# A change to a kernel

A Trainium2 kernel in raw Bass. Each change is traced through the code before it is run; then its result is given, and at the end why.

## The inputs

From the reference program:

~~~python
kernel_name = 'mk_perceiver_d1_seqx_r8_e1b402'
~~~

The reference program's inputs, by name, type and shape:

~~~text
x: float32 [4, 128, 128]
ctx_1024: float32 [4, 2048, 128]
fside_BxSxS2_0: float32 [4, 128, 2048]
mask_Bx1x1xS2_ff0: float32 [4, 1, 1, 2048]
L0_xattn_Wq: float32 [4, 128, 16, 64]
L0_xattn_Wk: float32 [4, 128, 16, 64]
L0_xattn_Wv: float32 [4, 128, 16, 64]
L0_xattn_Wo: float32 [4, 16, 64, 128]
L0_xattn_Wth: float32 [4, 1, 32]
L0_xattn_bth: float32 [4, 32]
L0_xattn_Wto: float32 [4, 32, 1]
L0_xattn_bto: float32 [4, 1]
L0_xattn_Wf1: float32 [4, 128, 512]
L0_xattn_bf1: float32 [4, 512]
L0_xattn_Wf2: float32 [4, 512, 128]
L0_xattn_bf2: float32 [4, 128]
L0_attn_Wq: float32 [16, 128, 8]
L0_attn_bq: float32 [16, 8]
L0_attn_Wk: float32 [16, 128, 8]
L0_attn_bk: float32 [16, 8]
L0_attn_Wv: float32 [16, 128, 8]
L0_attn_bv: float32 [16, 8]
L0_attn_Wo: float32 [128, 128]
L0_attn_bo: float32 [128]
L0_ffn_gate_w: float32 [8, 128]
L0_ffn_w1: float32 [8, 128, 512]
L0_ffn_b1: float32 [8, 512]
L0_ffn_w2: float32 [8, 512, 128]
L0_ffn_b2: float32 [8, 128]
~~~

## The kernel

This version passes the check below. Parts that the changes do not touch are left out, as marked.

~~~python
from contextlib import ExitStack
# ... lines 2 to 7 stand in the diff
B, F, D = 4, 128, 128
T = 2048
L, NH, HD = 4, 16, 64
K = 32
FILT = 512
NB = T // 128
# ... lines 14 to 19 stand in the diff
NEG = -1.0e9
# ... lines 21 to 32 stand in the diff
def small_count(kind, s, slot, who="av"):
    def n(k, upto=99):
        return sum(1 for j, w in SMALL[k].items() if w in who and j <= upto)
    if kind == FIRST:
        return n(FIRST, slot)
    if kind == MID:
        return (s - 1) * n(MID) + (n(FIRST) + n(MID, slot))
    return n(FIRST) + (STEPS - 2) * n(MID) + n(LAST, slot)
def by_engine(kind, s, slot):
    own = [j for j in SMALL[kind] if j < slot]
    if own:
        j = max(own)
        return SMALL[kind][j], small_count(kind, s, j, SMALL[kind][j])
    if kind == FIRST:
        return None, 0
    w = SMALL[MID][15]
    return w, small_count(kind, s, -1, w)
def perceiver(nc, a, out):
    xq, xk, xv, xo = (a["L0_xattn_" + n] for n in ("Wq", "Wk", "Wv", "Wo"))
    score_dram = nc.dram_tensor("score_weights", (L, 128, NH, 128), F32, kind="Internal").ap()
    value_dram = nc.dram_tensor("value_weights", (L, 128, NH, 128), F32, kind="Internal").ap()
    x_dram = a["x"].rearrange("b f d -> f b d")
    ctx_dram = a["ctx_1024"].rearrange("b (k p) d -> b p k d", p=128)
    side_dram = a["fside_BxSxS2_0"]
    mask_dram = a["mask_Bx1x1xS2_ff0"].rearrange("b o n t -> (b o n) t")
# ... lines 58 to 71 stand in the diff
        rdev = sbuf(top, "rdev", [128, B])
        with ExitStack() as mem:
            cross_attention(nc, a, top, mem, sem, sbuf, psum, locals())
        with ExitStack() as mem:
            self_attention_and_experts(nc, a, out, top, mem, sem, sbuf, psum, locals())
def cross_attention(nc, a, top, mem, sem, sbuf, psum, g_):
    x_all, ident, ones, half = g_["x_all"], g_["ident"], g_["ones"], g_["half"]
# ... lines 79 to 88 stand in the diff
    bias_sum = sbuf(mem, "bias_sum", [128, T])
    unit = sbuf(mem, "unit", [128, 2, T])
    mask = sbuf(mem, "mask", [128, T])
    gw_all = sbuf(mem, "gw_all", [128, L * 4 * K])
    gw_act = sbuf(mem, "gw_act", [128, 2 * K])
    gw_dve = sbuf(mem, "gw_dve", [128, K])
    gw_pool = sbuf(mem, "gw_pool", [128, 1])
    x_t = sbuf(mem, "x_t", [128, 128])
# ... lines 97 to 103 stand in the diff
    mix_t = sbuf(mem, "mix_t", [128, 256])
    y_sum = sbuf(mem, "y_sum", [128, 128])
    x_mid = sbuf(mem, "x_mid", [128, 128])
    f_n = sbuf(mem, "f_n", [128, 128])
    f_t = sbuf(mem, "f_t", [128, 128])
    hid_t = sbuf(mem, "hid_t", [128, FILT])
# ... lines 110 to 122 left out
    ps_s = psum(mem, "ps_s", [128, T])
    ps_t = psum(mem, "ps_t", [128, 2, 512])
    ps_u = psum(mem, "ps_u", [128, 512])
    ps_m = psum(mem, "ps_m", [128, 512])
# ... lines 127 to 129 left out
    exp_ready = sem("exp_ready")
    turned = sem("turned")
    turned_out_a = sem("turned_out_a")
    turned_out_v = sem("turned_out_v")
    mixing = sem("mixing")
# ... lines 135 to 140 stand in the diff
    mom_ready = sem("mom_ready")
    sd_ready = sem("sd_ready")
    bto_here = sem("bto_here")
    dve_step = sem("dve_step")
    gw_act_ready, gw_dve_ready = sem("gw_act_ready"), sem("gw_dve_ready")
    w_score_in, w_value_in = sem("w_score_in"), sem("w_value_in")
    ctx_lo_in, ctx_hi_in, ffn_in = sem("ctx_lo_in"), sem("ctx_hi_in"), sem("ffn_in")
    def at(s, per, off):
        return s * per + off
    def steps(eng, body):
        body(FIRST, 0)
        with eng.Fori(1, STEPS - 1) as s:
            body(MID, s)
        body(LAST, STEPS - 1)
    def slots(kind):
        return range(LAST_SLOTS if kind == LAST else NH)
    block = mem.enter_context(nc.Block())
    @block.sync
    def _(sp):
        def body(kind, s):
            if kind != FIRST:
                sp.wait_ge(small, small_count(kind, s, -1))
                lay = snap(sp, (s - 1) // B)
                sp.dma_start(wf1[:, :], a["L0_xattn_Wf1"][bass.ds(lay, 1), :, :].rearrange("l d n -> d (l n)")).then_inc(ffn_in, 16)
                sp.dma_start(wf2[:, :, :], a["L0_xattn_Wf2"][bass.ds(lay, 1), :, :].rearrange("l (c p) d -> p (l c) d", p=128)).then_inc(ffn_in, 16)
                sp.dma_start(bf1[:, :], a["L0_xattn_bf1"][bass.ds(lay, 1), :]).then_inc(ffn_in, 16)
                sp.dma_start(bf2[:, :], a["L0_xattn_bf2"][bass.ds(lay, 1), :]).then_inc(ffn_in, 16)
            if kind == MID:
                sp.wait_ge(small, small_count(kind, s, 0))
                lay = snap(sp, (s + 1) // B)
                sp.dma_start(w_score[:, :, :], score_dram[bass.ds(lay, 1)].rearrange("l p n d -> p (l n) d")).then_inc(w_score_in, 16)
            if kind != LAST:
                sp.wait_ge(bias_added, at(s, K, K + 1))
                b2 = snap(sp, (s + 2) % B)
                sp.dma_start(mask[:, :], mask_dram[bass.ds(b2, 1), :].to_broadcast([128, T])).then_inc(mask_loaded, 16)
            if kind != FIRST:
                b0 = snap(sp, s % B)
                sp.wait_ge(mixing, at(s, NH, -1))
                sp.dma_start(ctx_n[:, 0:NB // 2, :], ctx_dram[bass.ds(b0, 1), :, 0:NB // 2, :].rearrange("b p k d -> p (b k) d")).then_inc(ctx_lo_in, 16)
                sp.wait_ge(mixing, at(s, NH, 0))
                sp.dma_start(ctx_n[:, NB // 2:NB, :], ctx_dram[bass.ds(b0, 1), :, NB // 2:NB, :].rearrange("b p k d -> p (b k) d")).then_inc(ctx_hi_in, 16)
                sp.wait_ge(small, small_count(kind, s, 3))
                lay = snap(sp, s // B)
                sp.dma_start(w_value[:, :, :], value_dram[bass.ds(lay, 1)].rearrange("l p n d -> p (l n) d")).then_inc(w_value_in, 16)
        steps(sp, body)
    @block.gpsimd
    def _(pool):
        def body(kind, s):
            if kind != LAST:
                n = 1 if kind == FIRST else at(s, 2, 0)
                pool.wait_ge(mom_ready, n)
                pool.tensor_tensor(sd[:, 0:1], mom[:, 0, 1:2], half[:, 0:1], ALU.pow).then_inc(sd_ready, 1)
                lay = snap(pool, ((s + 2) % STEPS) // B)
# ... lines 194 to 200 stand in the diff
                pool.tensor_tensor(sd[:, 1:2], mom[:, 1, 1:2], half[:, 0:1], ALU.pow).then_inc(sd_ready, 1)
            if kind == LAST:
                pool.wait_ge(mom_ready, 2 * s + 1)
                pool.tensor_tensor(sd[:, 1:2], mom[:, 1, 1:2], half[:, 0:1], ALU.pow).then_inc(sd_ready, 1)
        steps(pool, body)
    @block.tensor
    def _(pe):
        def take_small(kind, s, slot):
            who, n = by_engine(kind, s, slot)
            if who is not None:
# ... lines 211 to 226 stand in the diff
                pe.wait_ge(exp_ready, at(s, NH, j))
            first = kind == FIRST and j == 1
            if c == 0 and not first:
                pe.wait_ge(turned_out_a, at(s, 3 * NH, 3 * j - 3))
            if c == 1 and not first:
# ... lines 232 to 234 left out
            for i in range(4):
                k = 4 * c + i
                mm = pe.transpose(ps_t[:, c % 2, i * 128:(i + 1) * 128],
                                  probs[:, (j + 1) % 2, k * 128:(k + 1) * 128], ident[:, :])
            mm.then_inc(turned, 1)
        def mix(kind, s, j, i):
            lower = j % 2 == 1
            par = ((j - 3 if lower else j - 4) // 2) % 2
            if i == 0:
                head = j - 3 if lower else j - 4
                if lower:
                    pe.wait_ge(turned_out_a, at(s, 3 * NH, 3 * (head + 1) + 2))
                    if not (kind == FIRST and j == 3):
                        pe.wait_ge(mix_out, at(s, NH // 2, head // 2))
                    if kind != FIRST and j == 3:
                        pe.wait_ge(ctx_lo_in, at(s, 16, 0))
                else:
                    pe.wait_ge(turned_out_a, at(s, 3 * NH, 3 * (head + 2)))
                    pe.wait_ge(turned_out_v, at(s, NH, head + 2))
                    if kind != FIRST and j == 4:
                        pe.wait_ge(ctx_hi_in, at(s, 16, 0))
            for k in (2 * i, 2 * i + 1):
                k += 0 if lower else NB // 2
                mm = pe.matmul(ps_u[:, 0:256], ctx_n[:, k, :], probs_t[:, par, k * 256:(k + 1) * 256],
                               start=k == 0, stop=k == NB - 1)
            if i == 3:
                mm.then_inc(mixing, 1)
        def project(kind, s, j):
            head = j - 5
            pe.wait_ge(mix_out, at(s, NH // 2, head // 2 + 1))
            if kind != FIRST and j == 5:
                pe.wait_ge(w_value_in, at(s, 16, 0))
            for i in range(2):
                mm = pe.matmul(ps_m[:, i * 128:(i + 1) * 128], mix_t[:, i * 128:(i + 1) * 128],
                               w_value[:, (head + i) % NH, :], start=True, stop=True)
            mm.then_inc(small, 1)
        def queries(kind, s, j, group):
            if kind == MID and j == 4:
                pe.wait_ge(w_score_in, at(s, 16, 0))
            if j == 4:
                pe.wait_ge(small_out_v, small_count(kind, s, 2, "v"))
            for i in range(4):
                mm = pe.matmul(ps_m[:, i * 128:(i + 1) * 128], w_score[:, 4 * group + i, :], x_t[:, :],
                               start=True, stop=True)
            mm.then_inc(small, 1)
        def small_product(kind, s, j):
            if j not in SMALL[kind]:
# ... lines 282 to 285 left out
            elif j == 0:
                queries(kind, s, j, 3)
            elif j in (4, 8, 12):
                queries(kind, s, j, j // 4 - 1)
            elif j == 2:
                pe.wait_ge(xn_ready, at(s, 1, 1))
                pe.transpose(ps_m[:, 0:128], x_n[:, :], ident[:, :]).then_inc(small, 1)
            elif j in (6, 20):
                pe.wait_ge(fn_ready, s + (j == 20))
                pe.transpose(ps_m[:, 0:128], f_n[:, :], ident[:, :]).then_inc(small, 1)
            elif j in (10, 21):
                pe.wait_ge(ffn_in, at(s, 64, 0))
                pe.wait_ge(small_out_v, small_count(kind, s, 6 if j == 10 else 20, "v"))
                for c in range(FC):
                    o = ps_m[:, c * 128:(c + 1) * 128]
                    pe.matmul(o, wf1[:, c * 128:(c + 1) * 128], f_t[:, :], start=c == 0, stop=False,
                              skip_group_check=True)
                for c in range(FC):
                    mm = pe.matmul(ps_m[:, c * 128:(c + 1) * 128], bf1[0:1, c * 128:(c + 1) * 128], ones[0:1, :],
                                   start=False, stop=True, skip_group_check=True)
                mm.then_inc(small, 1)
            elif j in (14, 22):
                pe.wait_ge(small_out_a, small_count(kind, s, 10 if j == 14 else 21, "a"))
                for c in range(FC):
                    pe.matmul(ps_m[:, 0:128], hid_t[:, c * 128:(c + 1) * 128], wf2[:, c, :], start=c == 0, stop=False)
                pe.matmul(ps_m[:, 0:128], ones[0:1, :], bf2[0:1, :], start=False, stop=True).then_inc(small, 1)
        def body(kind, s):
            for j in slots(kind):
                if j < NH:
                    scores(kind, s, j)
                for i in range(4):
                    if (kind != FIRST or j >= 1) and j <= NH:
                        turn(kind, s, j, i)
                    if (kind != FIRST or j >= 3) and j <= NH + 2:
# ... lines 320 to 323 left out
    def _(act):
        def unit_of(kind, s, nxt, k):
            n = at(s, K, nxt * K + k)
            bcol = snap(act, ((s + nxt) % B) * T)
            act.activation(unit[:, k % 2, :], side[:, bass.ds(bcol, T)], ACT.Relu,
                           scale=gw_act[:, k:k + 1], bias=gw_act[:, K + k:K + k + 1]).then_inc(unit_ready, 1)
        def chunk_out(kind, s, j, c, extra=()):
# ... lines 331 to 333 left out
            dst = probs_t[:, ((j + 1) // 2 + 1) % 2, :].rearrange("p (k h f) -> p k h f", k=NB, h=2)
            act.activation(dst[:, 4 * c:4 * c + 4, (j + 1) % 2, :],
                           ps_t[:, c % 2, :].rearrange("p (k f) -> p k f", k=4), ACT.Copy).then_inc(turned_out_a, 1)
        def body(kind, s):
            for j in slots(kind):
                turning = (kind != FIRST or j >= 1) and j <= NH
                more = kind != LAST
                free = [(bias_added, at(s, K, K + 2 * j))] if more else []
                if turning:
                    chunk_out(kind, s, j, 0, free)
                elif free:
# ... lines 345 to 349 left out
                if more and j == NH - 1:
                    act.wait_ge(unit_ready, at(s, K, 2 * K))
                if j < NH:
                    act.wait_ge(max_ready, at(s, NH, j + 1))
                    act.activation(probs[:, j % 2, :], probs[:, j % 2, :], ACT.Exp, bias=negmax[:, j % 2:j % 2 + 1],
                                   accum_out=sums[:, j:j + 1]).then_inc(exp_ready, 1)
                if more and j == NH - 1:
                    lay = snap(act, ((s + 2) % STEPS) // B)
                    act.activation(gw_act[:, :], gw_all[:, bass.ds(lay * (4 * K), 2 * K)], ACT.Copy).then_inc(gw_act_ready, 1)
                free = [(bias_added, at(s, K, K + 2 * j + 1))] if more else []
                if more and j == NH - 1:
                    free.append((gw_act_ready, at(s, 1, 1)))
                if turning:
                    chunk_out(kind, s, j, 2, free)
                elif free:
# ... lines 365 to 378 stand in the diff
        steps(act, body)
    @block.vector
    def _(dve):
        TOTALS = 5 + 2 * 6, 5 + 2 * 8 + 4
        def body(kind, s):
            done = [0]
            total_first, total_mid = TOTALS
            def count():
                if kind == FIRST:
                    return done[0]
                if kind == MID:
                    return (s - 1) * total_mid + (total_first + done[0])
                return total_first + (STEPS - 2) * total_mid + done[0]
# ... lines 392 to 395 left out
            def settle():
                dve.wait_ge(dve_step, count())
            def normalise(w, src, dst, ready):
                chain(dve.tensor_scalar(rs[:, w:w + 1], sd[:, w:w + 1], NORM_EPS, None, ALU.add))
# ... lines 400 to 402 left out
                dve.tensor_scalar(dst[:, :], src[:, :], mom[:, w, 0:1], rs[:, w:w + 1],
                                  ALU.subtract, ALU.mult).then_inc(ready, 1)
            for j in slots(kind):
                if j < NH:
                    for h in range(2):
                        if h == 0 and not (kind == FIRST and j < 2):
                            dve.wait_ge(turned, at(s, 4 * NH, 4 * j - 4))
                        dve.wait_ge(scored, at(s, 2 * NH, 2 * j + 1 + h))
                        if h == 0 and not (kind == FIRST and j == 0):
                            dve.wait_ge(max_ready, at(s, NH, j))
                        if h == 0 and j == 0 and kind != FIRST:
# ... lines 414 to 420 stand in the diff
                                      ALU.max, ALU.mult).then_inc(max_ready, 1)
                if kind != LAST:
                    if j == 0:
                        lay = snap(dve, ((s + 1) % STEPS) // B)
                        chain(dve.tensor_scalar(gw_dve[:, :], gw_all[:, bass.ds(lay * (4 * K) + 2 * K, K)], 1.0, None,
                                                ALU.mult))
                        settle()
                    for k in (2 * j, 2 * j + 1):
                        dve.wait_ge(unit_ready, at(s, K, K + k + 1))
                        dve.wait_ge(bias_added, at(s, K, K + k))
                        if k == 0:
                            dve.wait_ge(mask_ready, at(s, 1, 2))
                        dve.scalar_tensor_tensor(out=(bias if k == K - 1 else bias_sum)[:, :], in0=unit[:, k % 2, :],
                                                 scalar=gw_dve[:, k:k + 1], in1=(mask if k == 0 else bias_sum)[:, :],
                                                 op0=ALU.mult, op1=ALU.add).then_inc(bias_added, 1)
                if kind != LAST and j == 0:
                    bn = snap(dve, ((s + 1) % B) * D)
                    chain(dve.tensor_scalar(x_now[:, :], x_all[:, :, :].rearrange("p b d -> p (b d)")[:, bass.ds(bn, D)],
                                            1.0, None, ALU.mult))
# ... lines 440 to 444 left out
                if (kind != LAST and j == 1) or (kind != FIRST and j == 5):
                    if j == 1:
                        dve.wait_ge(sd_ready, 1 if kind == FIRST else at(s, 2, 0))
                        normalise(0, x_now, x_n, xn_ready)
                    else:
                        dve.wait_ge(sd_ready, at(s, 2, 1) if kind == MID else 2 * s)
                        normalise(1, x_mid, f_n, fn_ready)
                if j in SMALL[kind] and SMALL[kind][j] == "v":
                    if j % 2 == 1 and j < 20:
# ... lines 454 to 457 left out
                        for i in range(2):
                            dve.wait_ge(small, small_count(kind, s, j))
                            src = ps_m[:, i * 128:(i + 1) * 128]
                            if head + i == 0:
                                ins = chain(dve.tensor_scalar(y_sum[:, :], src, rsum[:, 0:1], None, ALU.mult))
                            elif i == 0:
                                ins = chain(dve.scalar_tensor_tensor(out=y_sum[:, :], in0=src, scalar=rsum[:, 0:1],
                                                                     in1=y_sum[:, :], op0=ALU.mult, op1=ALU.add))
                            else:
                                dve.scalar_tensor_tensor(out=y_sum[:, :], in0=src, scalar=rsum[:, 1:2],
                                                         in1=y_sum[:, :], op0=ALU.mult, op1=ALU.add).then_inc(small_out_v, 1)
                            if i == 0:
                                settle()
                        dve.wait_ge(small_out_v, small_count(kind, s, j, "v"))
                        if j in (3, 19):
                            bp = snap(dve, ((s + (3 if j == 3 else 0)) % B) * D)
                            chain(dve.tensor_tensor(x_mid[:, :], x_all[:, :, :].rearrange("p b d -> p (b d)")[:, bass.ds(bp, D)],
                                                    y_sum[:, :], ALU.add))
# ... lines 476 to 478 left out
                            dve.memset(pace[:, 3:4], 0.0)
                            dve.bn_aggr(mom[:, 1, :], st[:, 1, :]).then_inc(mom_ready, 1)
                        if j == 19:
                            dve.wait_ge(sd_ready, 2 * s + 1)
# ... lines 483 to 489 stand in the diff
                            dve.tensor_tensor(x_all[:, :, :].rearrange("p b d -> p (b d)")[:, bass.ds(bp, D)],
                                              ps_m[:, 0:128], x_mid[:, :], ALU.add).then_inc(small_out_v, 1)
                if (kind != FIRST or j >= 1) and j <= NH:
                    dve.wait_ge(turned, at(s, 4 * NH, 4 * j))
                    dst = probs_t[:, ((j + 1) // 2 + 1) % 2, :].rearrange("p (k h f) -> p k h f", k=NB, h=2)
                    dve.tensor_copy(dst[:, 12:16, (j + 1) % 2, :],
                                    ps_t[:, 1, :].rearrange("p (k f) -> p k f", k=4)).then_inc(turned_out_v, 1)
            return done[0]
        assert body(FIRST, 0) == TOTALS[0]
        with dve.Fori(1, STEPS - 1) as s:
            assert body(MID, s) == TOTALS[1]
        body(LAST, STEPS - 1)
def prologue(nc, a, mem, sem, sbuf, psum, v):
    x_all, ident, ones, half = v["x_all"], v["ident"], v["ones"], v["half"]
    stats, moments, dev, rdev = v["stats"], v["moments"], v["dev"], v["rdev"]
    ctx_t, side, ctx_n, q_t, w_score, w_value = (v[n] for n in ("ctx_t", "side", "ctx_n", "q_t", "w_score", "w_value"))
    bias, bias_sum, unit, mask, gw_all, gw_act, gw_dve, gw_pool = (
# ... lines 507 to 512 stand in the diff
    with ExitStack() as tmp:
        raw = sbuf(tmp, "raw", [128, 2, 4 * NH * HD])
        w_t = sbuf(tmp, "w_t", [128, 3, NH // 2, 128])
        ps = psum(tmp, "ps_pro", [128, 8, 512])
        filled = sem("filled")
        emptied_a, emptied_v = sem("emptied_a"), sem("emptied_v")
        x_in, gw_in = sem("x_in"), sem("gw_in")
        side_in = [sem(f"side_in{b}") for b in range(B)]
        raw_in = [sem(f"raw_in{i}") for i in range(2)]
        ctx_in = sem("ctx_in")
# ... lines 523 to 528 stand in the diff
            fills += [("turn_c", i, 0, c) for c in range(4)]
# ... lines 530 to 537 stand in the diff
            def store(i):
                for w, dst in enumerate((score_dram, value_dram)):
                    emptied(sp, where[("merge", i, w, 2)])
                    emptied(sp, where[("merge", i, w, 3)])
                    sp.dma_start(dst[L - 1 - i], (w_score, w_value)[w][:, :, :]).then_inc(merged_out[w], 16)
            sp.dma_start(x_all[:, :, :], v["x_dram"]).then_inc(x_in, 16)
            for l in range(L):
                gw = gw_all[:, l * 4 * K:(l + 1) * 4 * K]
                for n, name in enumerate(("Wth", "bth", "Wto")):
                    src = a["L0_xattn_" + name]
                    src = src[l:l + 1, :] if name == "bth" else src[l].rearrange("i k -> (i k)").rearrange("(o n) -> o n", o=1)
                    sp.dma_start(gw[:, n * K:(n + 1) * K], src.to_broadcast([128, K])).then_inc(gw_in, 16)
                sp.dma_start(gw[:, 3 * K:3 * K + 1], a["L0_xattn_bto"][l:l + 1, :].to_broadcast([128, 1])).then_inc(gw_in, 16)
            sp.dma_start(side[:, 0:T], v["side_dram"][0]).then_inc(side_in[0], 16)
            sp.dma_start(mask[:, :], v["mask_dram"][0:1, :].to_broadcast([128, T])).then_inc(mask_loaded, 16)
            for i in range(L):
                lay = L - 1 - i
# ... lines 555 to 560 left out
                if i >= 1:
                    sp.wait_ge(filled, where[("turn_c", i - 1, 0, 3)] + 1)
                sp.dma_start(ctx_n[:, :, :], v["ctx_dram"][B - 1 - i]).then_inc(ctx_in, 16)
                if i == 1:
                    sp.wait_ge(bias_added, 1)
                    sp.dma_start(mask[:, :], v["mask_dram"][1:2, :].to_broadcast([128, T])).then_inc(mask_loaded, 16)
                    for b in range(1, B):
                        sp.dma_start(side[:, b * T:(b + 1) * T], v["side_dram"][b]).then_inc(side_in[b], 16)
            for i in (2, 3):
                store(i)
            for w in range(2):
                sp.wait_ge(merged_out[w], 16 * L)
            for b in range(2, B):
                sp.wait_ge(side_in[b], 16)
        @block.gpsimd
        def _(pool):
            pool.memset(ident[:, :], 0.0).then_inc(consts, 1)
# ... lines 578 to 591 stand in the diff
            pool.wait_ge(rows, 2)
            pool.tensor_tensor(dev[:, 0:1], moments[:, 0, 1:2], half[:, 0:1], ALU.pow).then_inc(powed, 1)
# ... lines 594 to 600 stand in the diff
                bank = ps[:, n % 8, :]
                if what == "turn_w":
                    if (w, c) == (0, 0):
                        pe.wait_ge(raw_in[i % 2], 64 * (i // 2 + 1))
                    for k in range(4):
                        lo = w * 1024 + (4 * c + k) * 128
                        mm = pe.transpose(bank[:, k * 128:(k + 1) * 128], raw[:, i % 2, lo:lo + 128], ident[:, :])
                elif what == "turn_c":
                    if c == 0:
                        pe.wait_ge(ctx_in, 16 * (i + 1))
                    for k in range(4):
                        mm = pe.transpose(bank[:, k * 128:(k + 1) * 128], ctx_n[:, 4 * c + k, :], ident[:, :])
                elif what == "merge":
# ... lines 614 to 617 left out
                    rows_ = slice(64 * odd, 64 * odd + 64)
                    for k in range(4):
# ... lines 620 to 625 left out
                        mm = pe.matmul(bank[:, k * 128:(k + 1) * 128], lhs, rhs, start=True, stop=True)
                elif what == "turn_x":
                    pe.wait_ge(rows, 3)
                    mm = pe.transpose(bank[:, 0:128], x_n[:, :], ident[:, :])
                else:
                    if c == 0:
                        emptied(pe, where[("turn_x", 0, 0, 0)])
                        emptied(pe, where[("merge", L - 1, 1, 2)])
                        emptied(pe, where[("merge", L - 1, 1, 3)])
                    for k in range(4):
                        mm = pe.matmul(bank[:, k * 128:(k + 1) * 128], w_score[:, 4 * c + k, :], x_t[:, :],
                                       start=True, stop=True)
                mm.then_inc(filled, 1)
        def empty(eng, n, vector):
            what, i, w, c = fills[n]
            bank = ps[:, n % 8, :]
            eng.wait_ge(filled, n + 1)
            scale = 1.0
            if what == "turn_w":
# ... lines 645 to 655 stand in the diff
                odd, part = c // 2, c % 2
                dst = (w_score, w_value)[w][:, :, :].rearrange("p (m two) d -> p m two d", two=2)[:, 4 * part:4 * part + 4, odd, :]
                src = bank.rearrange("p (k f) -> p k f", k=4)
# ... lines 659 to 670 stand in the diff
            act.activation(gw_act[:, :], gw_all[:, 0:2 * K], ACT.Copy).then_inc(pro_gw_act, 1)
            act.wait_ge(pro_gw_act, 1)
            act.wait_ge(side_in[0], 16)
            nf = 0
            for k in range(K + 1):
                if k >= 2:
                    act.wait_ge(bias_added, k - 1)
                if k == K:
                    act.wait_ge(side_in[1], 16)
                src = side[:, (k // K) * T:(k // K + 1) * T]
                act.activation(unit[:, k % 2, :], src, ACT.Relu, scale=gw_act[:, k % K:k % K + 1],
                               bias=gw_act[:, K + k % K:K + k % K + 1]).then_inc(unit_ready, 1)
                while nf < len(mine[0]) and nf * K < (k + 1) * len(mine[0]):
                    empty(act, mine[0][nf], False)
                    nf += 1
        @block.vector
        def _(dve):
            n_own = [0]
            def own(ins):
                ins.then_inc(gw_own, 1)
                n_own[0] += 1
                dve.wait_ge(gw_own, n_own[0])
            dve.wait_ge(x_in, 16)
            for b in range(B):
                own(dve.bn_stats(stats[:, b, :], x_all[:, b, :]))
# ... lines 696 to 701 stand in the diff
                dve.wait_ge(unit_ready, k + 1)
                if k == 0:
                    dve.wait_ge(mask_ready, 1)
                else:
                    dve.wait_ge(bias_added, k)
                dve.scalar_tensor_tensor(out=(bias if k == K - 1 else bias_sum)[:, :], in0=unit[:, k % 2, :],
                                         scalar=gw_dve[:, k:k + 1], in1=(mask if k == 0 else bias_sum)[:, :],
                                         op0=ALU.mult, op1=ALU.add).then_inc(bias_added, 1)
                if k == 1:
                    dve.wait_ge(powed, 1)
                    for b in range(B):
                        own(dve.tensor_scalar(x_all[:, b, :], x_all[:, b, :], moments[:, b, 0:1], rdev[:, b:b + 1],
                                              ALU.subtract, ALU.mult))
                    own(dve.bn_stats(stats[:, 0, :], x_all[:, 0, :]))
                    dve.bn_aggr(moments[:, 0, :], stats[:, 0, :]).then_inc(rows, 1)
                if k == 4:
                    dve.wait_ge(powed, 2)
                    dve.wait_ge(rows, 2)
                    own(dve.tensor_scalar(dev[:, 0:1], dev[:, 0:1], NORM_EPS, None, ALU.add))
                    own(dve.reciprocal(rdev[:, 0:1], dev[:, 0:1]))
                    dve.tensor_scalar(x_n[:, :], x_all[:, 0, :], moments[:, 0, 0:1], rdev[:, 0:1],
                                      ALU.subtract, ALU.mult).then_inc(rows, 1)
                while nf < len(mine[1]) and nf * K < (k + 1) * len(mine[1]):
                    empty(dve, mine[1][nf], True)
                    nf += 1
def self_attention_and_experts(nc, a, out, top, mem, sem, sbuf, psum, v):
    x_all, ident, ones, half = v["x_all"], v["ident"], v["ones"], v["half"]
# ... lines 729 to 748 left out
    index = sbuf(mem, "index", [128, B, NE])
# ... lines 750 to 763 left out
    g1 = {n: sbuf(mem, "gcol_" + n, [128, B]) for n in ("top", "sum", "best", "pick", "second", "pick2")}
# ... lines 765 to 777 left out
    block = mem.enter_context(nc.Block())
# ... lines 779 to 801 left out
    def _(pool):
# ... lines 803 to 810 left out
        for e in range(NE):
            pool.memset(index[:, :, e], float(e)).then_inc(masked, 1)
        for n in range(3):
            pool.wait_ge(dev_in, n + 1)
            pool.tensor_tensor(rdev[:, :], dev[:, :], half[:, (n > 0):(n > 0) + 1].to_broadcast([128, B]),
                               ALU.pow).then_inc(powed2, 1)
    @block.tensor
    def _(pe):
# ... lines 819 to 824 left out
        for b in range(B):
            mm = pe.transpose(ps_a[:, 0, b * 128:(b + 1) * 128], xn[:, b, :], ident[:, :])
        mm.then_inc(pa, 1)
        pe.wait_ge(pa_out_v, 1)
        n = 0
        for w in (w_q, w_k):
            for c in range(4):
                bank = 1 + n % 3
                if n >= 3:
                    pe.wait_ge(pa_out_a, n - 2)
                pe.matmul(ps_a[:, bank, :], w[:, c, :, :].rearrange("p j k -> p (j k)"), xn_t[:, :],
# ... lines 836 to 838 left out
        for b in range(B):
# ... lines 840 to 842 left out
            mm = pe.matmul(o, ones[0:1, :], b_v[0:1, :], start=False, stop=True, skip_group_check=True)
        mm.then_inc(pa, 1)
        pe.wait_ge(pa_out_a, 8)
        pe.wait_ge(pa_out_v, 2)
        def logits(b):
            if b >= 1:
                pe.wait_ge(s_taken, b)
            for c in range(4):
                for j in range(4):
                    r = slice(32 * j, 32 * j + 32)
                    mm = pe.matmul(ps_a[:, j, c * 128:(c + 1) * 128], qh[r, c, b * 128:(b + 1) * 128],
                                   kh[r, c, b * 128:(b + 1) * 128], start=True, stop=True)
            mm.then_inc(s_ready, 1)
        logits(0)
        for b in range(B):
# ... lines 858 to 862 left out
            for h in range(SH):
                mm = pe.transpose(ps_b[:, h // 4, (h % 4) * 128:(h % 4 + 1) * 128], att[:, b % 2, h, :], ident[:, :])
            mm.then_inc(t_ready, 1)
            pe.wait_ge(t_out, b + 1)
            for h in range(SH):
                real = 4 * (h % 4) + h // 4
                mm = pe.matmul(ps_b[:, 0, real * SK:(real + 1) * SK], att_t[:, h, :], vh[:, b, real * SK:(real + 1) * SK],
                               start=True, stop=True)
            mm.then_inc(c_ready, 1)
# ... lines 872 to 877 left out
        for b in range(B):
            mm = pe.transpose(ps_a[:, 0, b * 128:(b + 1) * 128], xn[:, b, :], ident[:, :])
        mm.then_inc(x_t2, 1)
        pe.wait_ge(x_t2_out, 1)
        for b in range(B):
            mm = pe.matmul(ps_b[:, 3, b * NE:(b + 1) * NE], xn_t[:, b * 128:(b + 1) * 128], gate_t[:, :],
                           start=True, stop=True)
        mm.then_inc(gl_ready, 1)
# ... lines 886 to 894 left out
        for e in range(NE):
# ... lines 896 to 900 left out
            for b in range(B):
# ... lines 902 to 905 left out
                mm = pe.matmul(o, ones[0:1, :], b2[0:1, e * D:(e + 1) * D], start=False, stop=True, skip_group_check=True)
            mm.then_inc(y_ready, 1)
    @block.scalar
    def _(act):
        n = 0
        act.wait_ge(bt_out, 4)
        for w in range(2):
            for c in range(4):
                act.wait_ge(pa, n + 2)
                act.activation((qh, kh)[w][:, c, :], ps_a[:, 1 + n % 3, :], ACT.Identity,
                               bias=(b_q, b_k)[w][:, c:c + 1]).then_inc(pa_out_a, 1)
                n += 1
        for b in range(B):
# ... lines 919 to 921 left out
            act.activation(att_t[:, :, :].rearrange("p (a b) f -> p a (b f)", a=4), ps_b[:, :, :], ACT.Copy).then_inc(t_out, 1)
        act.wait_ge(gshift, 1)
        act.activation(g["p"][:, :, :], g["z"][:, :, :], ACT.Exp).then_inc(gexp, 1)
        for e in range(NE):
            for c in range(FC):
# ... lines 927 to 930 left out
                act.activation(hid[:, e % 2, c, :], ps_a[:, c, :], ACT.Silu, bias=b1_t[:, n:n + 1]).then_inc(h_out, 1)
    @block.vector
    def _(dve):
        n_own = [0]
        def own(ins):
            ins.then_inc(ve_step, 1)
            n_own[0] += 1
            dve.wait_ge(ve_step, n_own[0])
        def row_moments():
            for b in range(B):
                own(dve.bn_stats(stats[:, b, :], x_all[:, b, :]))
                own(dve.bn_aggr(moments[:, b, :], stats[:, b, :]))
        def normalise(ready):
            for b in range(B):
                dve.tensor_scalar(xn[:, b, :], x_all[:, b, :], moments[:, b, 0:1], rdev[:, b:b + 1],
                                  ALU.subtract, ALU.mult).then_inc(ready, 1)
# ... lines 947 to 949 left out
        own(dve.tensor_scalar(rdev[:, :], rdev[:, :], NORM_EPS, None, ALU.add))
        own(dve.reciprocal(rdev[:, :], rdev[:, :]))
# ... lines 952 to 954 left out
        own(dve.tensor_tensor(x_all[:, :, :], xn[:, :, :], x_in0[:, :, :], ALU.add))
        row_moments()
        dve.tensor_scalar(dev[:, :], moments[:, :, 1], LN_EPS, None, ALU.add).then_inc(dev_in, 1)
# ... lines 958 to 969 left out
        def shifted(b):
# ... lines 971 to 974 left out
            dve.scalar_tensor_tensor(out=lg, in0=ps_a[:, :, :].rearrange("p a (c f) -> p (a c) f", c=4),
                                     scalar=float(SK) ** -0.5,
                                     in1=causal[:, :].unsqueeze(1).to_broadcast([128, SH, F]),
                                     op0=ALU.mult, op1=ALU.add).then_inc(s_taken, 1)
            dve.wait_ge(s_taken, b + 1)
            own(dve.tensor_reduce(peak[:, :], lg, AX.X, ALU.max))
            dve.tensor_tensor(lg, lg, peak[:, :].unsqueeze(2).to_broadcast([128, SH, F]), ALU.subtract).then_inc(s_shift, 1)
        shifted(0)
        for b in range(B):
# ... lines 984 to 986 left out
            own(dve.tensor_reduce(total[:, 0, :], att[:, b % 2, :, :], AX.X, ALU.add))
            own(dve.reciprocal(total[:, 1, :].rearrange("p (c j) -> p j c", c=4),
                               total[:, 0, :].rearrange("p (j c) -> p j c", j=4)))
            dve.wait_ge(c_ready, b + 1)
            dve.tensor_tensor(mixed[:, :, :], ps_b[:, 0, 0:128].rearrange("p (h k) -> p h k", k=SK),
                              total[:, 1, :].unsqueeze(2).to_broadcast([128, SH, SK]), ALU.mult).then_inc(c_out, 1)
# ... lines 993 to 995 left out
            dve.tensor_tensor(x_all[:, b, :], ps_b[:, 2, 0:128], x_all[:, b, :], ALU.add).then_inc(o_out, 1)
        dve.wait_ge(o_out, B)
        row_moments()
        dve.tensor_scalar(dev[:, :], moments[:, :, 1], LN_EPS, None, ALU.add).then_inc(dev_in, 1)
# ... lines 1000 to 1003 left out
        def col(n):
            return g1[n][:, :].unsqueeze(2).to_broadcast([128, B, NE])
        dve.wait_ge(gl_ready, 1)
        own(dve.tensor_copy(g["z"][:, :, :], ps_b[:, 3, 0:B * NE].rearrange("p (b e) -> p b e", b=B)))
        own(dve.tensor_reduce(g1["top"][:, :], g["z"][:, :, :], AX.X, ALU.max))
        dve.tensor_tensor(g["z"][:, :, :], g["z"][:, :, :], col("top"), ALU.subtract).then_inc(gshift, 1)
# ... lines 1010 to 1026 left out
        for e in range(NE):
# ... lines 1028 to 1030 left out
            for b in range(B):
                ins = dve.scalar_tensor_tensor(out=y[:, b, :], in0=ps_b[:, e % 2, b * 128:(b + 1) * 128],
# ... lines 1033 to 1053 left out
~~~

## The check

Each version is built for the chip and then run in the instruction-level simulator with its race detector on. The run must end, and the outputs must be finite and agree with the reference within bounds. A version can fail by a data race, a semaphore race, a deadlock, NaN or inf, wrong values, a read of memory that it has not written, or a refusal by the build. The simulator fills memory that was never written with NaN and refuses most reads of bytes that still belong to an earlier tile. The race detector takes semaphore waits and drains, with what follows from them, as order. Queue order serves between TensorE's matmuls and transposes, except in the row-tile case below; on another engine it does not order a compute instruction's write after an earlier compute instruction's read, whatever the distance. It also counts as data races, when nothing orders them, two engines on one PSUM bank and 32-partition quadrant, reads included; two matmuls from different row tiles of one tiling mode into one bank and quadrant; and two Pool instructions in which different Q7 cores both read or both write the same 16 partitions, the cores being counted from each operand's start partition. A wait on an engine's compute instruction covers its earlier compute instructions. Most reads of SBUF or PSUM bytes last written under another tensor's name are refused, padding included.

## Change 1, to the kernel above

~~~diff
--- before.py
+++ after.py
@@ -2,6 +2,7 @@
 import concourse.bass as bass
 from concourse import mybir
 F32 = mybir.dt.float32
+F16 = mybir.dt.float16
 ALU = mybir.AluOpType
 ACT = mybir.ActivationFunctionType
 AX = mybir.AxisListType
@@ -14,6 +15,7 @@
 FC = FILT // 128
 STEPS = L * B
 NORM_EPS = 1e-6
+Q_UP = 64.0
 LN_EPS = 1e-5
 NE = 8
 SH, SK = 16, 8
@@ -21,12 +23,13 @@
 LOW = -3.0e38
 FIRST, MID, LAST = 0, 1, 2
 SMALL = {
-    FIRST: {0: "a", 2: "v", 4: "a", 5: "v", 7: "v", 8: "a", 9: "v", 11: "v", 12: "a", 13: "v", 15: "v"},
-    MID: {0: "a", 1: "v", 2: "v", 3: "v", 4: "a", 5: "v", 6: "v", 7: "v", 8: "a", 9: "v", 10: "a",
-          11: "v", 12: "a", 13: "v", 14: "v", 15: "v"},
-    LAST: {0: "a", 1: "v", 3: "v", 5: "v", 6: "v", 7: "v", 9: "v", 10: "a", 11: "v", 13: "v", 14: "v",
+    FIRST: {0: "v", 2: "v", 4: "v", 5: "v", 7: "v", 8: "v", 9: "v", 11: "v", 12: "v", 13: "v", 15: "v"},
+    MID: {0: "v", 1: "v", 2: "v", 3: "v", 4: "v", 5: "v", 6: "v", 7: "v", 8: "v", 9: "v", 10: "v",
+          11: "v", 12: "v", 13: "v", 14: "v", 15: "v"},
+    LAST: {0: "v", 1: "v", 3: "v", 5: "v", 6: "v", 7: "v", 9: "v", 10: "v", 11: "v", 13: "v", 14: "v",
            15: "v", 17: "v", 19: "v", 20: "v", 21: "a", 22: "v"},
 }
+QUERY_SLOTS = (4, 8, 12, 0)
 LAST_SLOTS = 23
 def snap(eng, value):
     return value if isinstance(value, int) else eng.snap(value)
@@ -58,14 +61,14 @@
     with ExitStack() as top:
         def sem(name):
             return top.enter_context(nc.semaphore(name))
-        def sbuf(ctx, name, shape):
-            return ctx.enter_context(nc.sbuf_tensor(name, shape, F32))
+        def sbuf(ctx, name, shape, dtype=F32):
+            return ctx.enter_context(nc.sbuf_tensor(name, shape, dtype))
         def psum(ctx, name, shape):
             return ctx.enter_context(nc.psum_tensor(name, shape, F32))
         x_all = sbuf(top, "x_all", [128, B, D])
         ident = sbuf(top, "ident", [128, 128])
         ones = sbuf(top, "ones", [128, 128])
-        half = sbuf(top, "half", [128, 2])
+        half = sbuf(top, "half", [128, 3])
         stats = sbuf(top, "stats", [128, B, 6])
         moments = sbuf(top, "moments", [128, B, 2])
         dev = sbuf(top, "dev", [128, B])
@@ -79,10 +82,10 @@
     stats, moments, dev, rdev = g_["stats"], g_["moments"], g_["dev"], g_["rdev"]
     score_dram, value_dram, x_dram = g_["score_dram"], g_["value_dram"], g_["x_dram"]
     ctx_dram, side_dram, mask_dram = g_["ctx_dram"], g_["side_dram"], g_["mask_dram"]
-    ctx_t = sbuf(mem, "ctx_t", [128, B * T])
+    ctx_t = sbuf(mem, "ctx_t", [128, 2, B * T], F16)
     side = sbuf(mem, "side", [128, B * T])
     ctx_n = sbuf(mem, "ctx_n", [128, NB, 128])
-    q_t = sbuf(mem, "q_t", [128, NH, 128])
+    q_t = sbuf(mem, "q_t", [128, 2, NH, 128], F16)
     w_score = sbuf(mem, "w_score", [128, NH, 128])
     w_value = sbuf(mem, "w_value", [128, NH, 128])
     bias = sbuf(mem, "bias", [128, T])
@@ -97,7 +100,7 @@
     x_n = sbuf(mem, "x_n", [128, 128])
     x_now = sbuf(mem, "x_now", [128, 128])
     unit_ready, bias_added = sem("unit_ready"), sem("bias_added")
-    mask_loaded, mask_ready = sem("mask_loaded"), sem("mask_ready")
+    mask_loaded, mask_summed, mask_ready = sem("mask_loaded"), sem("mask_summed"), sem("mask_ready")
     prologue(nc, a, mem, sem, sbuf, psum, {**g_, **locals()})
     probs = sbuf(mem, "probs", [128, 2, T])
     probs_t = sbuf(mem, "probs_t", [128, 2, NB * 256])
@@ -135,6 +138,7 @@
     mix_out = sem("mix_out")
     small = sem("small")
     small_out_a, small_out_v = sem("small_out_a"), sem("small_out_v")
+    upper_ready = sem("upper_ready")
     y_added = sem("y_added")
     xn_ready = sem("xn_ready")
     fn_ready = sem("fn_ready")
@@ -194,7 +198,9 @@
                 pool.tensor_copy(gw_pool[:, :], gw_all[:, bass.ds(lay * (4 * K) + 3 * K, 1)]).then_inc(bto_here, 1)
                 pool.wait_ge(bto_here, at(s, 1, 1))
                 pool.wait_ge(mask_loaded, at(s, 16, 48))
-                pool.tensor_tensor(mask[:, :], mask[:, :], gw_pool[:, 0:1].to_broadcast([128, T]), ALU.add).then_inc(mask_ready, 1)
+                pool.tensor_tensor(mask[:, :], mask[:, :], gw_pool[:, 0:1].to_broadcast([128, T]), ALU.add).then_inc(mask_summed, 1)
+                pool.wait_ge(mask_summed, at(s, 1, 3))
+                pool.tensor_tensor(mask[:, :], mask[:, :], half[:, 2:3].to_broadcast([128, T]), ALU.mult).then_inc(mask_ready, 1)
             if kind != FIRST:
                 n = at(s, 2, 1) if kind == MID else 2 * s
                 pool.wait_ge(mom_ready, n)
@@ -211,16 +217,18 @@
                 pe.wait_ge(small_out_a if who == "a" else small_out_v, n)
         def scores(kind, s, j):
             if j == 12:
-                pe.wait_ge(small_out_a, small_count(kind, s, 0, "a"))
+                pe.wait_ge(small_out_v, small_count(kind, s, 0, "v"))
             elif j == 0 and kind != FIRST:
-                pe.wait_ge(small_out_a, small_count(kind, s, -1, "a"))
+                pe.wait_ge(small_out_v, small_count(kind, s, -1, "v"))
             bcol = snap(pe, (s % B) * T)
             for h in range(2):
                 if not (kind == FIRST and j == 0):
                     pe.wait_ge(taken, at(s, 2 * NH, 2 * j - 1 + h))
-                for c in (2 * h, 2 * h + 1):
-                    rhs = ctx_t[:, bass.ds(bcol + c * 512, 512)]
-                    mm = pe.matmul(ps_s[:, c * 512:(c + 1) * 512], q_t[:, j, :], rhs, start=True, stop=True)
+                for q_part, c_part, c in ((0, 0, 0), (0, 1, 0), (0, 0, 1), (0, 1, 1), (1, 0, 0), (1, 0, 1)):
+                    lo = (2 * h + c) * 512
+                    mm = pe.matmul(ps_s[:, lo:lo + 512], q_t[:, q_part, j, :],
+                                   ctx_t[:, c_part, bass.ds(bcol + lo, 512)],
+                                   start=(q_part, c_part) == (0, 0), stop=q_part == 1)
                 mm.then_inc(scored, 1)
         def turn(kind, s, j, c):
             if c == 0:
@@ -365,14 +373,14 @@
                     act.wait_ge(*free[0])
                 if more:
                     unit_of(kind, s, 1 if j < NH - 1 else 2, (2 * j + 2) % K)
-                if j in SMALL[kind] and SMALL[kind][j] == "a":
+                if j in SMALL[kind] and (SMALL[kind][j] == "a" or j in QUERY_SLOTS):
                     act.wait_ge(small, small_count(kind, s, j))
                     if j in (10, 21):
                         act.activation(hid_t[:, :], ps_m[:, :], ACT.Relu).then_inc(small_out_a, 1)
                     else:
-                        group = 3 if j == 0 else j // 4 - 1
-                        act.activation(q_t[:, 4 * group:4 * group + 4, :],
-                                       ps_m[:, :].rearrange("p (n f) -> p n f", n=4), ACT.Copy).then_inc(small_out_a, 1)
+                        group = QUERY_SLOTS.index(j)
+                        act.activation(q_t[:, 0, 4 * group:4 * group + 4, :],
+                                       ps_m[:, :].rearrange("p (n f) -> p n f", n=4), ACT.Copy).then_inc(upper_ready, 1)
                 if j % 2 == 0 and (kind != FIRST or j >= 4) and j <= NH + 2:
                     act.wait_ge(mixing, at(s, NH, j - 2))
                     act.activation(mix_t[:, :], ps_u[:, 0:256], ACT.Copy).then_inc(mix_out, 1)
@@ -414,7 +422,7 @@
                             dve.wait_ge(bias_added, at(s, K, K))
                         dve.memset(pace[:, h:h + 1], 0.0)
                         lo, hi = h * (T // 2), (h + 1) * (T // 2)
-                        dve.tensor_tensor_reduce(probs[:, j % 2, lo:hi], ps_s[:, lo:hi], bias[:, lo:hi], 1.0, LOW,
+                        dve.tensor_tensor_reduce(probs[:, j % 2, lo:hi], ps_s[:, lo:hi], bias[:, lo:hi], 1.0 / Q_UP, LOW,
                                                  ALU.add, ALU.max, tops[:, h:h + 1]).then_inc(taken, 1)
                     dve.wait_ge(taken, at(s, 2 * NH, 2 * j + 2))
                     dve.tensor_scalar(negmax[:, j % 2:j % 2 + 1], tops[:, 0:1], tops[:, 1:2], -1.0,
@@ -483,7 +491,13 @@
                             normalise(1, x_mid, f_n, fn_ready)
                     else:
                         dve.wait_ge(small, small_count(kind, s, j))
-                        if j in (2, 6, 20):
+                        if j in QUERY_SLOTS:
+                            group = QUERY_SLOTS.index(j)
+                            dve.wait_ge(upper_ready, at(s, 4, 1 + sorted(QUERY_SLOTS).index(j)))
+                            heads = slice(4 * group, 4 * group + 4)
+                            dve.tensor_tensor(q_t[:, 1, heads, :], ps_m[:, :].rearrange("p (n f) -> p n f", n=4),
+                                              q_t[:, 0, heads, :], ALU.subtract).then_inc(small_out_v, 1)
+                        elif j in (2, 6, 20):
                             dve.tensor_copy((x_t if j == 2 else f_t)[:, :], ps_m[:, 0:128]).then_inc(small_out_v, 1)
                         else:
                             bp = snap(dve, ((s + (3 if j == 14 else 0)) % B) * D)
@@ -507,6 +521,7 @@
         v[n] for n in ("bias", "bias_sum", "unit", "mask", "gw_all", "gw_act", "gw_dve", "gw_pool"))
     x_t, x_n, x_now = v["x_t"], v["x_n"], v["x_now"]
     unit_ready, bias_added, mask_loaded, mask_ready = (v[n] for n in ("unit_ready", "bias_added", "mask_loaded", "mask_ready"))
+    mask_summed = v["mask_summed"]
     score_dram, value_dram = v["score_dram"], v["value_dram"]
     weights = [a["L0_xattn_W" + n].rearrange("l d n h -> l d (n h)") for n in "qkv"]
     wo_dram = a["L0_xattn_Wo"].rearrange("l n h d -> l (n h) d").rearrange("l (c p) d -> l p c d", p=128)
@@ -523,6 +538,7 @@
         merged_out = sem("score_weights_out"), sem("value_weights_out")
         consts, rows, powed, gw_own = sem("consts"), sem("rows"), sem("powed"), sem("gw_own")
         pro_gw_act = sem("pro_gw_act")
+        uppers = sem("uppers")
         fills = []
         for i in range(L):
             fills += [("turn_w", i, w, c) for w in range(3) for c in range(2)]
@@ -530,8 +546,10 @@
             fills += [("merge", i, w, c) for w in range(2) for c in range(4)]
         fills += [("turn_x", 0, 0, 0)] + [("query", 0, 0, c) for c in range(3)]
         where = {f: i for i, f in enumerate(fills)}
+        split = [f[0] in ("turn_c", "query") for f in fills]
+        by_vector = [split[i] or i % 2 == 1 for i in range(len(fills))]
         def emptied(eng, i):
-            eng.wait_ge((emptied_a, emptied_v)[i % 2], i // 2 + 1)
+            eng.wait_ge(emptied_v if by_vector[i] else emptied_a, by_vector[:i + 1].count(by_vector[i]))
         block = tmp.enter_context(nc.Block())
         @block.sync
         def _(sp):
@@ -578,14 +596,18 @@
             pool.memset(ones[:, :], 1.0).then_inc(consts, 1)
             pool.memset(half[:, 0:1], 0.5).then_inc(consts, 1)
             pool.memset(half[:, 1:2], -0.5).then_inc(consts, 1)
-            pool.wait_ge(consts, 4)
+            pool.memset(half[:, 2:3], Q_UP).then_inc(consts, 1)
+            pool.wait_ge(consts, 5)
             pool.affine_select(out=ident[:, :], in_=ident[:, :], compare_op=ALU.not_equal, fill=1.0, base=0,
                                pattern=[[-1, 128]], channel_multiplier=1).then_inc(consts, 1)
             pool.wait_ge(gw_in, 16 * 4 * L)
             def add_bto(n):
                 pool.wait_ge(mask_loaded, 16 * (n + 1))
                 pool.tensor_tensor(mask[:, :], mask[:, :], gw_all[:, 3 * K:3 * K + 1].to_broadcast([128, T]),
-                                   ALU.add).then_inc(mask_ready, 1)
+                                   ALU.add).then_inc(mask_summed, 1)
+                pool.wait_ge(mask_summed, n + 1)
+                pool.tensor_tensor(mask[:, :], mask[:, :], half[:, 2:3].to_broadcast([128, T]),
+                                   ALU.mult).then_inc(mask_ready, 1)
             add_bto(0)
             pool.wait_ge(rows, 1)
             pool.tensor_tensor(rdev[:, :], dev[:, :], half[:, 1:2].to_broadcast([128, B]), ALU.pow).then_inc(powed, 1)
@@ -594,7 +616,7 @@
             add_bto(1)
         @block.tensor
         def _(pe):
-            pe.wait_ge(consts, 5)
+            pe.wait_ge(consts, 6)
             for n, (what, i, w, c) in enumerate(fills):
                 if n >= 8:
                     emptied(pe, n - 8)
@@ -645,11 +667,12 @@
                 if i >= 1 and (w, c) in ((0, 0), (0, 1)):
                     eng.wait_ge(filled, where[("merge", i - 1, 1, 3)] + 1)
                 if w == 0:
-                    scale = float(HD) ** -0.5
+                    scale = float(HD) ** -0.5 * Q_UP
                 dst, src = w_t[:, w, 4 * c:4 * c + 4, :], bank.rearrange("p (k f) -> p k f", k=4)
             elif what == "turn_c":
                 lo = (B - 1 - i) * T + c * 512
-                dst, src = ctx_t[:, lo:lo + 512], bank
+                dst, src = ctx_t[:, int(vector), lo:lo + 512], bank
+                upper = ctx_t[:, 0, lo:lo + 512]
             elif what == "merge":
                 if i >= 1:
                     eng.wait_ge(merged_out[w], 16 * i)
@@ -659,12 +682,19 @@
             elif what == "turn_x":
                 dst, src = x_t[:, :], bank[:, 0:128]
             else:
-                dst, src = q_t[:, 4 * c:4 * c + 4, :], bank.rearrange("p (k f) -> p k f", k=4)
-            if vector:
+                dst, src = q_t[:, int(vector), 4 * c:4 * c + 4, :], bank.rearrange("p (k f) -> p k f", k=4)
+                upper = q_t[:, 0, 4 * c:4 * c + 4, :]
+            if split[n] and vector:
+                eng.wait_ge(uppers, split[:n + 1].count(True))
+                eng.tensor_tensor(dst, src, upper, ALU.subtract).then_inc(emptied_v, 1)
+            elif split[n]:
+                eng.activation(dst, src, ACT.Copy).then_inc(uppers, 1)
+            elif vector:
                 eng.tensor_scalar(dst, src, scale, None, ALU.mult).then_inc(emptied_v, 1)
             else:
                 eng.activation(dst, src, ACT.Copy, scale=scale).then_inc(emptied_a, 1)
-        mine = [[n for n in range(len(fills)) if n % 2 == p] for p in range(2)]
+        mine = ([n for n in range(len(fills)) if split[n] or not by_vector[n]],
+                [n for n in range(len(fills)) if by_vector[n]])
         @block.scalar
         def _(act):
             act.wait_ge(gw_in, 16 * 4 * L)
@@ -696,6 +726,8 @@
                 own(dve.bn_aggr(moments[:, b, :], stats[:, b, :]))
             dve.tensor_scalar(dev[:, :], moments[:, :, 1], LN_EPS, None, ALU.add).then_inc(rows, 1)
             dve.wait_ge(gw_in, 16 * 4 * L)
+            wto = gw_all[:, :].rearrange("p (l n) -> p l n", l=L)[:, :, 2 * K:3 * K]
+            own(dve.tensor_scalar(wto, wto, Q_UP, None, ALU.mult))
             own(dve.tensor_copy(gw_dve[:, :], gw_all[:, 2 * K:3 * K]))
             nf = 0
             for k in range(K):
~~~

### Trace

1. Hunks in diff order.
 - `F16` is added, and `Q_UP = 64.0`.
 - `SMALL` is rewritten: every entry becomes "v" except LAST 21. `QUERY_SLOTS = (4, 8, 12, 0)` is added.
 - `sbuf` takes a dtype; `half` grows to 3 columns.
 - `ctx_t` and `q_t` become two-part fp16.
 - `mask_summed` and `upper_ready` are added.
 - Pool gets a second mask instruction, multiplying by `half[:, 2:3]`.
 - `scores` waits on `small_out_v` and issues six matmuls per half of `ps_s`.
 - ACT writes `q_t[:, 0]` in query slots; DVE writes `q_t[:, 1]`.
 - `tensor_tensor_reduce` scales by `1.0 / Q_UP`.
 - The prologue gets `uppers`, `split`, `by_vector`, a fifth memset, a scaled `w_t`, and `wto` scaled in place.

2. Constants and mask. `consts` now counts 5 memsets, then `affine_select` makes 6. Pool waits for 5 and PE for 6, which agree. In `add_bto(0)` the sum increments `mask_summed` to 1, Pool waits for 1, and the product increments `mask_ready`. For n=1 the wait is 2. In the main loop `at(s, 1, 3)` gives 3 at s=0, the third sum. The wait on a Pool semaphore between the two instructions is what the Trainium skill asks for between dependent Pool instructions. Closed.

3. Scale. `w_t` for w=0 carries 64, so the scores do; `wto` carries 64, so the unit terms do; the mask plus bto carries 64. The reduction scales the sum by 1/64. `wto` covers columns 2K to 3K of each layer, while ACT reads 0 to 2K and Pool 3K, so no overlap arises there. `own` waits before the copy into `gw_dve`. The factors match.

4. Prologue splitting. For a `turn_c` or `query` fill, both `mine` lists hold it. ACT writes part 0 and increments `uppers`; DVE waits for `split[:n + 1].count(True)`, reads the same PSUM bank and part 0, writes part 1 and increments `emptied_v`. The ACT read is over before the DVE read, so the bank has one engine at a time. `emptied` counts fills of the same owner up to i, matching one increment per fill. For an unsplit fill, parity decides as before. Both lists run in fill order, and ACT's half needs no DVE half of the same fill. No cycle is seen.

5. Scores. For each 512-column bank the order is (0,0) with start, (0,1), then (1,0) with stop, the two banks interleaved. Only the first has start, and each bank belongs to one group at a time, so no cleared bits lose a sum. Both operands are fp16 and the output is fp32 in PSUM. The part (1,1) is dropped, a term of about 2^-22 relative size. Closed.

6. Query slots in the main loop. Slots sorted are 0, 4, 8, 12, so `at(s, 4, 1 + index)` is 1, 2, 3, 4 at s=0, 5 to 8 at s=1, and 61 at s=15 for slot 0. FIRST, MID and LAST contain these slots (LAST only 0). ACT increments `upper_ready` once per query slot. Does DVE block ACT in the slot? ACT's waits before the upper copy are for bias terms and turned chunks. DVE issues its two bias terms earlier in the slot, and ACT's own three chunks do not need DVE's copy of the fourth. PE then waits on `small_out_v`, incremented by the subtraction, which follows ACT's read. This closes.

7. `SMALL` again, entry by entry. Before, MID had `8: "a", 9: "v", 10: "a"`, and LAST had `10: "a"`. After, both have `10: "v"`, though slot 10 is not a query slot. Is slot 10 still served as the hidden layer? ACT's condition is `SMALL[kind][j] == "a" or j in QUERY_SLOTS`. For MID j=10 the first half is "v" == "a", false; 10 is not in (4, 8, 12, 0), so that is false too. The line `act.activation(hid_t[:, :], ps_m[:, :], ACT.Relu)` is skipped in MID, and likewise in LAST slot 10; only LAST slot 21 runs it.

8. Who takes slot 10 instead? DVE's condition is `SMALL[kind][j] == "v"`, true. j is even, so the else branch waits on `small`; 10 is not a query slot and not in (2, 6, 20). It falls to the last branch: `x_all` at `(s + 0) % B` receives `ps_m[:, 0:128]` plus `x_mid`. At s=1 this puts the first quarter of the unrectified hidden layer into batch 1 of `x_all`. It increments `small_out_v`, so the count stays whole and PE passes on: nothing hangs here.

9. Follow the reader. PE at j=14, s=1 waits `small_out_a` for `small_count(MID, 1, 10, "a")`. With no "a" in FIRST or MID this is (1-1)*0 + 0 = 0, met at once. Then PE issues `pe.matmul(ps_m[:, 0:128], hid_t[:, c * 128:(c + 1) * 128], wf2[:, c, :], ...)`. Who writes `hid_t` before that? FIRST has no slot 10, and MID no longer writes it; the sole printed write comes in LAST slot 21. So the first read, in step 1, takes bytes that were never written under the name `hid_t`.

10. What do those bytes hold? `hid_t` is allocated after `prologue` returns, following `probs` (16 KiB) and `probs_t` (32 KiB). The prologue's `raw` (32 KiB) and `w_t` (12 KiB) covered 44 KiB from the place where `probs` begins, provided allocation is a stack. On that basis `hid_t` lies past them in untouched memory filled with NaN. Under another layout it would hold bytes of another tensor, which is also refused. Either way it is an unwritten read.

11. Could a race come earlier? The stray `x_all` write at s=1 touches batch 1, whose read into `x_now` happened in step 0, slot 0, under a chained and waited sequence. `ps_m` is read by DVE after `small`, with ACT not touching it in slot 10. None is found on the printed lines before slot 14.

12. Forecast. The splitting, scaling and semaphores trace clean. The certain fault is slot 10 marked "v": on every schedule the first MID step reads an unwritten `hid_t` at slot 14. A corrupted `x_all` is met as a value only later, and NaN would be the consequence of the read. The read of never-written memory is expected first.

Verdict before the run: it reads memory that it has not written, or goes out of bounds (chance of passing: 3 in 100).

### Result

The version read memory that it had not written, or went out of bounds.

~~~text
RuntimeError: Attempt to read data for sbuf tensor hid_t (id: 40) accessed memory that's uninitialized
~~~

## Trying a fix

Steps 7 to 9 found this fault: `SMALL` marks slot 10 "v" in MID and LAST, so ACT skips its `hid_t` write. PE's slot 14 wait asks `small_out_a` for 0 at s=1 and reads the `hid_t` that the message names. Both entries need "a" again.

~~~diff
--- before.py
+++ after.py
@@ -25,7 +25,7 @@
 SMALL = {
     FIRST: {0: "v", 2: "v", 4: "v", 5: "v", 7: "v", 8: "v", 9: "v", 11: "v", 12: "v", 13: "v", 15: "v"},
-    MID: {0: "v", 1: "v", 2: "v", 3: "v", 4: "v", 5: "v", 6: "v", 7: "v", 8: "v", 9: "v", 10: "v",
+    MID: {0: "v", 1: "v", 2: "v", 3: "v", 4: "v", 5: "v", 6: "v", 7: "v", 8: "v", 9: "v", 10: "a",
           11: "v", 12: "v", 13: "v", 14: "v", 15: "v"},
-    LAST: {0: "v", 1: "v", 3: "v", 5: "v", 6: "v", 7: "v", 9: "v", 10: "v", 11: "v", 13: "v", 14: "v",
+    LAST: {0: "v", 1: "v", 3: "v", 5: "v", 6: "v", 7: "v", 9: "v", 10: "a", 11: "v", 13: "v", 14: "v",
            15: "v", 17: "v", 19: "v", 20: "v", 21: "a", 22: "v"},
 }
~~~

ACT writes `hid_t` in slot 10 and DVE leaves `x_all` alone there. The `small_out_a` count becomes s after slot 10 of step s, 15 and then 16 in LAST, and PE waits for it at slots 11 and 14. The `small_out_v` counts drop slot 10 everywhere alike. The remaining risk is a race or a numeric error in the fp16 splitting that the early stop hid; the traced order shows none. Chance of passing: 88 in 100.

The patched version passed the check.

The run confirms the repair in the simulator and its race detector; the version was not run on a chip. It cures the fault and gives up only the two slot 10 reassignments: the splitting, the scaling and the query slots of the change stay. PE's wait at slot 11 rests on left-out lines, since no printed line calls `take_small`; the one at slot 14 is printed. The MID and LAST hunks were tested only together.

## Why change 1 failed

The rule lies in ACT's dispatch line: a slot's work on ACT runs only if `SMALL[kind][j] == "a"` or the slot is in `QUERY_SLOTS`, and slot 10 is the hidden layer, not a query. Before the change its "a" both selected the Relu and made PE's wait count it. By the code a chip would be harmed too (not run): stale bytes would enter the matmul, and `x_all` would be overwritten.

The trace in hindsight. Steps 7 to 9 decided it, and their numbers hold when recounted, as do 1 to 4, 5 to 8 and 61 for `upper_ready` in step 6, and the 44 KiB of `raw` and `w_t` in step 10. Step 2 states the rule on Pool too widely: the Trainium skill, in "GPSIMD Engine Reference", asks for the wait where a Pool instruction reads partitions that a different Q7 core wrote in the one before. Here both instructions work on `mask[:, :]` from the same start partition, so each core reads back its own partitions. Step 6 lists ACT's waits incompletely: before the upper copy ACT also waits for `max_ready`. DVE raises it in the same slot, ahead of its two bias terms, so that step still closes. Step 10 rested on a guess, "provided allocation is a stack"; the message's "uninitialized" settles that the bytes counted as never written. The side fault of step 8, the stray `x_all` write, is gone from the patched version.

To carry over. When a table that assigns slots to engines is edited, check for each changed entry that the new engine's branches still perform that slot's own work, and that the consumer's wait still counts the instruction that does this work.
